# A change to a kernel

A Trainium2 kernel in raw Bass. Each change is traced through the code before it is run; then its result is given, and at the end why.

## The inputs

From the reference program:

~~~python
kernel_name = 'mk_gnn_preln_d1_gnn_r8_0468a0'
_drawn_inputs = setup_inputs
def setup_inputs(seed: int=0):
    np.random.seed(seed)
    _w = jnp.asarray
    def _rec_inputs():
        import jax
        import jax.numpy as jnp
        _gk = jax.random.key(seed)
        x = -0.0003713 + 1 * jax.random.normal(jax.random.fold_in(_gk, 1), (12500, 128), jnp.float32)
        _s = jax.random.randint(jax.random.fold_in(_gk, 2), (100000,), 0, 12500, jnp.int32)
        _d = jax.random.randint(jax.random.fold_in(_gk, 3), (100000,), 0, 12500, jnp.int32)
        _loop = jnp.arange(12500, dtype=jnp.int32)
        src = jnp.concatenate([_s, _d, _loop])
        dst = jnp.concatenate([_d, _s, _loop])
        _o = jnp.argsort(dst, stable=True)
        src = src[_o]
        dst = dst[_o]
        return (x, src, dst)
    x, src, dst = _rec_inputs()
    def _L0_gnn_setup():
        import jax, jax.numpy as jnp
        import numpy as np
        N = 12500
        E = 75000
        D_IN = 128
        D = 128
        L = 3
        def gru_cell(m, h, w_ih, w_hh, b_ih, b_hh):
            gi = m @ w_ih.T + b_ih
            gh = h @ w_hh.T + b_hh
            ir, iz, inn = jnp.split(gi, 3, axis=-1)
            hr, hz, hn = jnp.split(gh, 3, axis=-1)
            r = jax.nn.sigmoid(ir + hr)
            z = jax.nn.sigmoid(iz + hz)
            n = jnp.tanh(inn + r * hn)
            return (1.0 - z) * n + z * h
        key = jax.random.key(seed)
        ks = jax.random.split(key, 10)
        s = 1.0 / np.sqrt(D)
        x = jax.random.normal(ks[0], (N, D_IN), dtype=jnp.float32)
        edge_index = jax.random.randint(ks[1], (2, E), 0, N, dtype=jnp.int64)
        lin_w = jax.random.normal(ks[2], (D, D_IN), dtype=jnp.float32) * (1.0 / np.sqrt(D_IN))
        lin_b = jnp.zeros((D,), dtype=jnp.float32)
        weight = jax.random.normal(ks[3], (L, D, D), dtype=jnp.float32) * s
        w_ih = jax.random.normal(ks[4], (3 * D, D), dtype=jnp.float32) * s
        w_hh = jax.random.normal(ks[5], (3 * D, D), dtype=jnp.float32) * s
        b_ih = jnp.zeros((3 * D,), dtype=jnp.float32)
        b_hh = jnp.zeros((3 * D,), dtype=jnp.float32)
        return {'x': x, 'lin_w': lin_w, 'lin_b': lin_b, 'weight': weight, 'w_ih': w_ih, 'w_hh': w_hh, 'b_ih': b_ih, 'b_hh': b_hh, 'edge_index': edge_index}
    _L0_gnn_all = _L0_gnn_setup()
    _L0_gnn_in = {k: v for k, v in _L0_gnn_all.items() if k in ('lin_w', 'lin_b', 'weight', 'w_ih', 'w_hh', 'b_ih', 'b_hh')}
    del _L0_gnn_all
    return {'x': x, 'src': src, 'dst': dst, 'L0_gnn_lin_w': _L0_gnn_in['lin_w'], 'L0_gnn_lin_b': _L0_gnn_in['lin_b'], 'L0_gnn_weight': _L0_gnn_in['weight'], 'L0_gnn_w_ih': _L0_gnn_in['w_ih'], 'L0_gnn_w_hh': _L0_gnn_in['w_hh'], 'L0_gnn_b_ih': _L0_gnn_in['b_ih'], 'L0_gnn_b_hh': _L0_gnn_in['b_hh']}
def setup_inputs(seed=0):
    import zlib
    import numpy as np
    out = dict(_drawn_inputs(seed))
    spreads = {'L0_gnn_lin_b': (0.0, 0.1), 'L0_gnn_b_ih': (0.0, 0.1), 'L0_gnn_b_hh': (0.0, 0.1)}
    factors = {}
    for name, (base, spread) in spreads.items():
        noise = np.random.default_rng([zlib.crc32(name.encode()), seed]).standard_normal(out[name].shape)
        drawn = base * np.exp(spread * noise) if base else spread * noise
        out[name] = jnp.asarray(drawn.astype(out[name].dtype))
    for name, factor in factors.items():
        out[name] = (out[name] * factor).astype(out[name].dtype)
    return out
~~~

## The kernel

This version passes the check below. Parts that the changes do not touch are left out, as marked.

~~~python
from contextlib import ExitStack
import concourse.bass as bass
from concourse import mybir
P = 128
LAYERS = 3
EPS = 1e-5
TN = 256
TB = TN // P
QC = 4
QE = QC * P
W = 36
SQ = 26
DQ = 12
GQ = SQ - DQ
HB = 7
SLW = 256
RW = 2 * HB * W
RING = 4
PIECES = 3
MW = PIECES * P
ABUF = 3
UBUF = 2
HALVES = 2
SUBLOW = (0, 0, 11, 19)
# ... lines 25 to 35 stand in the diff
MARGIN = 2.5
TILE_SPACING = (2, 1, 1)
XW = 32
STATES = 3
PTN = 512
PTB = PTN // P
PRO = 5
# ... lines 43 to 48 left out
F16 = mybir.dt.float16
F32R = mybir.dt.float32r
DVE_E = mybir.EngineType.DVE
# ... lines 52 to 56 left out
def gated_graph_layers(nc, x, src, dst, lin_wT, lin_b, weight, w_ihT, w_hhT, b_ih, b_hh, out, messages, plain, states,
                       counts):
    NPAD = x.shape[0]
    NT = out.shape[0] // TN
    NODES = NT * TN
    NB = NODES // P
    ROUNDS = NB // (2 * HB)
    SLICES = 2 * ROUNDS
    PASSES = NPAD // (PTN * PRO)
    NQ = src.shape[1] // QC
    NSB = NQ // SQ
    AGG = NODES + W
    assert NPAD % (PTN * PRO) == 0 and NQ % SQ == 0 and out.shape[0] % TN == 0 and NB % (2 * HB) == 0
    assert NPAD >= NODES and NT <= P and NQ <= 512 and PASSES >= 2
    GSB = GQ // 2
    G_STEPS = NSB * GSB
    KD = int(NSB * FIRST_DENSE)
    KG = NSB - KD
    TURN = KG * SQ // 2
    STEPS = [TURN + KD * GSB, G_STEPS, G_STEPS]
    STEP0 = [0, STEPS[0], STEPS[0] + G_STEPS]
    TOTAL = sum(STEPS)
    BUILDS = NSB * DQ
    BUILD_ROUNDS = BUILDS * ROUNDS
    PARTS = NB // (2 * HB)
    BUILD_ORDER = list(range(KG, NSB)) + list(range(KG))
    DENSE_OF = [list(range(KG, NSB)), list(range(NSB)), list(range(NSB))]
    DENSE0 = [0, KD, KD + NSB]
    DENSE_FROM = [TURN, 0, 0]
    def quads_of(layer, s):
        if layer == 0 and s < TURN:
            return 2 * s, 2 * s + 1
        i = s - DENSE_FROM[layer]
        first = SQ * (DENSE_OF[layer][0] + i // GSB) + DQ + 2 * (i % GSB)
# ... lines 91 to 104 stand in the diff
        k, offset = last // SQ, last % SQ
        i = k - DENSE_OF[layer][0]
# ... lines 107 to 113 stand in the diff
        free = 0
        for t in range(NT):
            s = max(ready_after(layer, t) + 1, free)
            at[s] = t
            free = s + (TILE_SPACING[layer] if s < DENSE_FROM[layer] else 1)
        return at
    TILES_AT = [schedule(layer) for layer in range(LAYERS)]
    TILES_LAST = [{STEPS[layer] + TILE_SPACING[layer] * t: t for t in range(NT)} for layer in range(LAYERS)]
    def low_lag(layer, s):
        return 3 if s < DENSE_FROM[layer] else 2
    def low_tile(layer, tiles_at, s, lag):
        return tiles_at[s - lag] if s - lag in tiles_at and low_lag(layer, s - lag) == lag else None
    def all_steps(layer, tiles_at):
# ... lines 127 to 150 stand in the diff
        for where, blocks in sorted(blocks_at.items()):
            for d in blocks:
                v, b = d // HB, d % HB
                for j, (_, last) in enumerate(UNITS):
# ... lines 155 to 161 stand in the diff
            if layer and not ahead:
                where = max(where, (layer, 0))
# ... lines 164 to 178 stand in the diff
        def sem(name):
            return ctx.enter_context(nc.semaphore(name))
        aggT = sb("aggT", [P, AGG])
        ST0 = NB * P * 4
        XP = NPAD * 4
        DI = NQ * QC * 4
        DI0 = XP + 8 * P
        PB = max(ST0 + ABUF * DQ * SLW * 2, DI0 + DI + 16 * NQ + 4 * RW + 4 * NQ)
        region = sb("messages_region", [P, PB // 4])
# ... lines 188 to 207 left out
        psum = ctx.enter_context(nc.psum_tensor("psum", [P, 8, PTN], F32))
# ... lines 209 to 222 left out
        def half_at(reg, byte, n, dt):
            return reg[:, byte // 4:byte // 4 + n // 2].bitcast(dt)
# ... lines 225 to 260 left out
        keys = f32_at(region, DI0, DC)
        los = f32_at(region, DI0 + 4 * DC, DC)
        split_i = i32_at(region, EX0, DC)
        XB = NB * sum(SUBW) * 2
        xs = [[half_at(region, b * XB + NB * sum(SUBW[:c]) * 2, NB * SUBW[c], BF16)
               for c in range(QC)] for b in range(2)]
        iota_x = half_at(region, 2 * XB, XIOTA, F16)
        LO0 = 2 * XB + 2 * XIOTA
# ... lines 269 to 277 stand in the diff
        xx = half_at(temps, 2 * TN * 4, QC * RW, BF16).rearrange("p (c w) -> p c w", w=RW)
        xlo = half_at(temps, 2 * TN * 4 + QC * RW * 2, QC * P, BF16).rearrange("p (c w) -> p c w", w=P)
        assert QC * RW * 2 + QC * P * 2 <= 5 * TN * 4
        xcount = f32_at(temps, 8 * TN * 4, RW)
        m32 = xres
        bn = sb("bn", [P, PRO * PTB, 6])
# ... lines 284 to 325 left out
        s_sum = sem("step_summed")
        s_add = sem("gathered_sums_added")
# ... lines 328 to 335 left out
        s_zero = sem("sums_cleared")
# ... lines 337 to 341 left out
        s_left = sem("messages_left_psum")
# ... lines 343 to 349 left out
        s_res = [sem(f"pieces_loaded_{i}") for i in range(PARTS)]
# ... lines 351 to 354 left out
        s_bld = sem("round_counted")
        s_ev = sem("counts_left_psum")
        s_ast = [sem(f"counts_stored_{b}") for b in range(EVSLOTS)]
        s_al = [sem(f"counts_loaded_{b}") for b in range(ABUF)]
        s_dense = sem("dense_units_used")
# ... lines 360 to 362 left out
        s_dadd = sem("superblock_sums_added")
# ... lines 364 to 366 left out
        s_xA0 = sem("extra_counts_in_psum")
        s_xA = sem("extra_counts_ready")
        s_xd = sem("extra_rounds_applied")
        s_xdone = sem("extra_windows_of_layer_done")
        s_xadd = sem("extra_window_added")
        GATE_R, GATE_Z = psum[:, 0, 0:TN], psum[:, 0, TN:2 * TN]
# ... lines 373 to 379 stand in the diff
            return ap.rearrange("p (b d) -> p b d", d=P)
        def staggered(*stages, between=None):
            for step in range(PRO + len(stages) - 1):
                if step == PRO and between:
                    between()
                for k, stage in enumerate(stages):
                    if 0 <= step - k < PRO:
                        stage(step - k)
# ... lines 388 to 392 left out
        def unit_used(engine, w):
            if w >= 0:
                engine.wait_ge(s_dense, w + 1)
# ... lines 396 to 400 left out
        def _(sp):
            for i in range(PASSES):
                sp.dma_start(blocks(xp[:, i * PRO * PTN:(i + 1) * PRO * PTN]), tile_rows(x, i * PRO * PTN, PRO * PTN)
                             ).then_inc(s_xl[i], 16)
                if i == 0:
                    sp.dma_start(lin, lin_wT).then_inc(s_w, 16)
                    sp.dma_start(bias[:, 6:7], lin_b).then_inc(s_w, 16)
                    sp.dma_start(wmsg0, weight[0]).then_inc(s_w, 16)
                    for k in range(1, LAYERS):
                        sp.dma_start(wmsg[:, (k - 1) * P:k * P], weight[k]).then_inc(s_w, 16)
                    sp.dma_start(wih[:], w_ihT).then_inc(s_w, 16)
                    sp.dma_start(whh[:], w_hhT).then_inc(s_w, 16)
                    sp.dma_start(bias[:, 0:3], b_ih).then_inc(s_w, 16)
                    sp.dma_start(bias[:, 3:6], b_hh).then_inc(s_w, 16)
            sp.dma_start(dst_i, dst).then_inc(s_dstl, 16)
            sp.dma_start(edge_src[:], src).then_inc(s_src, 16)
            for i in range(PASSES):
                def h0_out(s):
                    t = i * PRO + s
                    sp.wait_ge(s_h0, t + 1)
                    sp.dma_start(states[:, t * PTN:(t + 1) * PTN], h0[:, s, :]).then_inc(s_h0T[s], 16)
                def m0_out(s):
                    t = i * PRO + s
                    sp.wait_ge(s_p320, t + 1)
                    sp.dma_start(tile_rows(plain[0], t * PTN, PTN), blocks(m0[:, s, :])).then_inc(s_plain0[s], 16)
                    sp.wait_ge(s_p30, t + 1)
                    sp.dma_start(tile_rows(messages[0], t * PTN, PTN), pc0[:, s]).then_inc(s_m0st[s], 16)
                staggered(h0_out, m0_out)
            sp.wait_ge(s_late, 1)
            sp.dma_start(plan[0:1, 1, 0:NT], needed[0:NT, :].bitcast(I32)).then_inc(s_laterow, 16)
            def messages_in(layer, i):
                sp.dma_start(res[:, 2 * HB * i:2 * HB * (i + 1), :],
                             tile_rows(plain[layer], 2 * HB * P * i, 2 * HB * P)).then_inc(s_res[i], 16)
            def counts_in(v):
                used, j = v // SLICES, v % SLICES
                k = DENSE_OF[0][used] if used < KD else (used - KD) % NSB
# ... lines 437 to 449 stand in the diff
                    if v % 2 and v // 2 < PARTS:
                        i = v // 2
                        if layer:
                            sp.wait_ge(s_low, UN * (first - SLICES + 2 * i + 2))
                            sp.wait_ge(s_plain, 16 * ((layer - 1) * NT + min(NT, 2 * HB * P * (i + 1) // TN)))
                        messages_in(layer, i)
                    counts_in(first + v)
        @block.gpsimd
        def _(pool):
# ... lines 459 to 462 left out
            nc.gpsimd.iota(iota_i, [[1, RW]], base=0, channel_multiplier=0).then_inc(s_const, 1)
            nc.gpsimd.iota(group_i, [[1, NQ]], base=1, channel_multiplier=0).then_inc(s_const, 1)
            nc.gpsimd.iota(xhi_i[:, 0:1], [[0, 1]], base=TN, channel_multiplier=TN).then_inc(s_const, 1)
            nc.gpsimd.memset(eps, EPS).then_inc(s_const, 1)
            nc.gpsimd.memset(aggT[:, BORROWED:AGG], 0.0).then_inc(s_agg0, 1)
            for t in range(PASSES * PRO):
                s, b = t % PRO, t % PRO % 4
                pool.wait_ge(s_r10, t + 1)
                nc.gpsimd.tensor_copy(pc0[:, s, :, P:2 * P], blocks(r10[:, b, :])).then_inc(s_p20, 1)
# ... lines 472 to 479 left out
            for layer in range(LAYERS):
                if layer:
                    pool.wait_ge(s_mst, 16 * NT * layer)
# ... lines 483 to 492 left out
        def flag_value(engine, which):
            _, values = nc.values_load_multi_w_load_instructions(
# ... lines 495 to 498 left out
        def _(act):
            act.wait_ge(s_const, 6)
            act.wait_ge(s_w, 16 * (7 + LAYERS - 1))
# ... lines 502 to 505 left out
            for i in range(PASSES):
                def relu_of(s):
                    act.wait_ge(s_xT, i * PRO + s + 1)
                    nc.scalar.activation(u[:, s, :], psum[:, s % 2, :], ACT.Relu).then_inc(s_u, 1)
# ... lines 510 to 515 left out
                def top_of(s):
# ... lines 517 to 519 left out
                    nc.scalar.copy(pc0[:, s, :, 0:P], blocks(psum[:, 4 + s % 4, :])).then_inc(s_p10, 1)
                    if i:
                        act.wait_ge(s_plain0[s], 16 * i)
                    nc.scalar.copy(m0[:, s, :], psum[:, 4 + s % 4, :]).then_inc(s_p320, 1)
# ... lines 524 to 530 left out
            def state_tile_in(g):
# ... lines 532 to 534 left out
                if layer:
                    act.wait_ge(s_hst, 16 * (g - NT + 1))
                act.dma_start(hbuf[g % STATES], states[:, t * TN:(t + 1) * TN]).then_inc(s_hl[g % STATES], 16)
# ... lines 538 to 546 left out
            def candidate(layer, t):
# ... lines 548 to 550 left out
                if layer < LAYERS - 1:
                    nc.scalar.activation(blocks(aggT[:, t * TN:(t + 1) * TN]),
                                         ident[:].unsqueeze(1).to_broadcast([P, TB, P]), ACT.Copy, scale=0.0
                                         ).then_inc(s_zero, 1)
                else:
                    act.wait_ge(s_left, g)
                    act.wait_ge(s_plain, 16 * NT * (LAYERS - 1))
                    act.dma_start(blocks(xres), tile_rows(x, t * TN)).then_inc(s_xres, 16)
            def top_piece(layer, t):
# ... lines 560 to 563 left out
                act.dma_start(states[:, t * TN:(t + 1) * TN], hnew).then_inc(s_hst, 16)
                act.wait_ge(s_m, g + 1)
                act.wait_ge(s_plain, 16 * g)
                nc.scalar.copy(m32, MSG).then_inc(s_m32, 1)
                act.wait_ge(s_mst, 16 * g)
                nc.scalar.copy(pc[:, :, 0:P], blocks(MSG)).then_inc(s_p1, 1)
                act.wait_ge(s_m32, g + 1)
                act.dma_start(tile_rows(plain[layer + 1], t * TN), blocks(m32)).then_inc(s_plain, 16)
            def middle_piece(layer, t):
                g = layer * NT + t
                if layer < LAYERS - 1:
                    act.wait_ge(s_left, g + 1)
                    nc.scalar.copy(pc[:, :, P:2 * P], blocks(r1)).then_inc(s_p2, 1)
            def store(layer, t):
                g = layer * NT + t
                if layer < LAYERS - 1:
                    act.wait_ge(s_p3, g + 1)
                    act.dma_start(tile_rows(messages[layer + 1], t * TN), pc[:]).then_inc(s_mst, 16)
                else:
                    act.wait_ge(s_left, g + 1)
                    act.dma_start(tile_rows(out, t * TN), blocks(mst)).then_inc(s_outst, 16)
            def widen(w):
                v = w // UN
                cols = slice(*(W * b for b in UNITS[w % UN]))
                if w % UN == 0:
                    act.wait_ge(s_al[v % ABUF], 16 * (v // ABUF + 1))
                unit_used(act, w - UBUF * UN)
                nc.scalar.copy(wide_counts[:, v % UBUF, :, cols], stage[v % ABUF][:, :, cols]).then_inc(s_wide, 1)
            def step_begin(layer, tiles_at, s):
                if s - 1 in tiles_at:
                    candidate(layer, tiles_at[s - 1])
                if s - 2 in tiles_at:
                    top_piece(layer, tiles_at[s - 2])
                if s in tiles_at:
                    gates(layer, tiles_at[s])
            def step_end(layer, tiles_at, s, units):
                if s - 2 in tiles_at:
                    middle_piece(layer, tiles_at[s - 2])
                for w in units.get((layer, s), ()):
                    widen(w)
# ... lines 604 to 626 stand in the diff
                    layer_steps(layer, TILES_AT[layer], units_and_sums(AHEAD, True)[0])
            act.end_ifs()
            with act.If(general > 0):
                for layer in range(LAYERS):
                    layer_steps(layer, TILES_LAST[layer], units_and_sums(BEHIND, False)[0])
            act.end_ifs()
            act.wait_ge(s_outst, 16 * NT)
        @block.tensor
        def _(pe):
            pe.wait_ge(s_w, 16 * (7 + LAYERS - 1))
            pe.wait_ge(s_const, 2)
            for i in range(PASSES):
                def bank_read(count, s):
                    if s >= 2:
                        pe.wait_ge(count, i * PRO + s - 1)
                    elif i:
                        pe.wait_ge(count, i * PRO - (s == 1))
# ... lines 644 to 679 left out
            def next_messages(layer, t):
                g = layer * NT + t
                pe.wait_ge(s_h, g + 1)
                pe.wait_ge(s_left, g)
                for b in range(TB):
                    cols = slice(b * P, (b + 1) * P)
                    if layer == LAYERS - 1:
                        mm = nc.tensor.transpose(MSG[:, cols], hnew[:, cols], ident[:])
                    else:
                        mm = nc.tensor.matmul(MSG[:, cols], hnew[:, cols], wmsg[:, layer * P:(layer + 1) * P],
                                              start=True, stop=True)
                mm.then_inc(s_m, 1)
            def gate_products(layer, t, s, summed, general):
                g = layer * NT + t
                if g:
                    pe.wait_ge(s_z, g)
# ... lines 696 to 703 stand in the diff
                for gate, bank, alone in ((0, GATE_R, False), (1, GATE_Z, False), (2, GATE_IN, True)):
                    nc.tensor.matmul(bank, wih[:, gate * P:(gate + 1) * P], nodes, start=alone, stop=True,
                                     skip_group_check=not alone).then_inc(s_gate, 1)
            def rows_ready(n):
                pe.wait_ge(s_oh, n + 1)
                if n >= 2:
                    pe.wait_ge(s_add, 2 * (n - 1))
                pe.wait_ge(s_rows[n % RING], 16 * 2 * QC * (n // RING + 1))
            def sum_chunk(n, i):
                h, c = i // QC, i % QC
                for k in range(PIECES):
                    mm = nc.tensor.matmul(window(n, h), rows[:, n % RING, i, k * P:(k + 1) * P],
                                          onehot[:, n % 3, i, :], start=(c == 0 and k == 0),
                                          stop=(c == QC - 1 and k == PIECES - 1))
                if i == 2 * QC - 1:
                    mm.then_inc(s_sum, 1)
# ... lines 720 to 728 stand in the diff
                    mm = nc.tensor.matmul(by_block[:, :, SUBLOW[c]:SUBLOW[c] + SUBW[c]], blocks_oh[j % 2][:, c, :],
                                          x_round, start=(k == 0), stop=True, skip_group_check=(k > 0))
                mm.then_inc(s_bld, 1)
            def dense_block(d):
                kg, b = d // NB, d % NB
                v = d // HB
                unit = next(j for j, (_, last) in enumerate(UNITS) if d % HB < last)
                w = UN * v + unit
                if d % HB == UNITS[unit][0]:
# ... lines 738 to 744 stand in the diff
                for half in range(HALVES):
                    mm = nc.tensor.matmul(psum[:, 6 + kg % 2, 0:DQ * W],
                                          halves[:, v % UBUF, b % HB, half * P:(half + 1) * P],
                                          wide_counts[:, v % UBUF, :, cols], start=(b == 0 and half == 0),
                                          stop=(b == NB - 1 and half == HALVES - 1))
                if d % HB == UNITS[unit][1] - 1:
                    mm.then_inc(s_dense, 1)
# ... lines 752 to 754 left out
            def extra_windows(layer, wide):
                with pe.If(wide > 0):
                    for i in range(PARTS):
                        pe.wait_ge(s_res[i], 16 * (layer + 1))
                    pe.wait_ge(s_dadd, DQ * (DENSE0[layer] + len(DENSE_OF[layer])))
                    with pe.Fori(0, NQ) as q:
                        windows = pe.value_load(plan[0:1, 1, bass.ds(q, 1)], min_val=0, max_val=NODES // XW + 2)
                        with pe.If(windows > 0):
                            with pe.Fori(0, windows):
                                for i in range(ROUNDS):
# ... lines 765 to 771 left out
                                    for b in range(2 * HB):
                                        mm = nc.tensor.matmul(
                                            psum[:, 7, 0:W], res[:, 2 * HB * i + b, :], xcount[:, b * W:(b + 1) * W],
                                            start=(i == 0 and b == 0), stop=(i == ROUNDS - 1 and b == 2 * HB - 1))
                                    mm.then_inc(s_xd, 1)
                        pe.end_ifs()
                pe.end_ifs()
            pe.wait_ge(s_flags, 1)
# ... lines 780 to 785 stand in the diff
                        extra_windows(layer, wide)
                    if s < STEPS[layer]:
                        rows_ready(n)
                        for i in range(2 * QC):
                            sum_chunk(n, i)
                    if s - 2 in tiles_at:
                        next_messages(layer, tiles_at[s - 2])
                    if s in tiles_at:
                        gate_products(layer, tiles_at[s], s, summed, wide is not None)
                    if s < STEPS[layer] and layer == 0:
                        for r in range(rounds_by(s), rounds_by(s + 1)):
                            count_round(r)
                    for d in blocks_at.get((layer, s), ()):
                        dense_block(d)
# ... lines 800 to 809 left out
        def _(dve):
# ... lines 811 to 857 left out
            dve.wait_ge(s_w, 16 * (7 + LAYERS - 1))
# ... lines 859 to 893 left out
            nc.vector.tensor_reduce(needed[0:NT, :], needs[0:NT, :], AX_X, ALU.max).then_inc(s_plan, 1)
            nc.vector.tensor_scalar(tile_bound, tile_bound, NQ / NODES, MARGIN, ALU.mult, ALU.add).then_inc(s_plan, 1)
            dve.wait_ge(s_plan, 9 + QC)
            nc.vector.tensor_tensor(needed[0:NT, :], needed[0:NT, :], tile_bound[0:NT, :], ALU.is_gt).then_inc(s_late, 1)
# ... lines 898 to 908 left out
            nc.vector.tensor_reduce(small[0:1, 13:14], plan[0:1, 1, 0:NT].bitcast(F32), AX_X, ALU.max).then_inc(s_plan, 1)
# ... lines 910 to 929 left out
            for c in range(QC):
                nc.vector.scalar_tensor_tensor(chunk_of(keys, c, DQ), chunk_of(split_i, c, DQ), float(SUBW[c]),
                                               chunk_of(edge_rel[:], c, SQ), ALU.mult, ALU.add).then_inc(s_keys, 1)
# ... lines 933 to 935 left out
            general = flag_value(DVE_E, 1)
# ... lines 937 to 944 left out
            def extra_windows(layer, wide):
                with dve.If(wide > 0):
                    if layer:
                        dve.wait_ge(s_zero, NT * layer)
                        dve.wait_ge(s_plain, 16 * NT * layer)
                    with dve.Fori(0, NQ) as q:
                        windows = dve.value_load(plan[0:1, 1, bass.ds(q, 1)], min_val=0, max_val=NODES // XW + 2)
                        with dve.If(windows > 0):
                            low = dve.value_load(plan[0:1, 0, bass.ds(q, 1)], min_val=0, max_val=NODES - 1)
# ... lines 954 to 968 left out
                            with dve.Fori(0, windows):
# ... lines 970 to 976 left out
                                for i in range(ROUNDS):
# ... lines 978 to 984 left out
                                    nc.vector.tensor_copy(xcount, psum[:, 6, 0:RW]).then_inc(s_xA, 1)
                                dve.reg_add(all_rounds, rounds_done, 1)
                                dve.wait_ge(s_xd, dve.snap(all_rounds))
                                cols = aggT[:, bass.ds(dve.snap(extra_low, min_val=0, max_val=NODES), W)]
                                nc.vector.tensor_tensor(cols, cols, psum[:, 7, 0:W], ALU.add).then_inc(s_xadd, 1)
# ... lines 990 to 994 left out
            def lows_of(first, count):
                _, values = nc.values_load_multi_w_load_instructions(
                    plan[0:1, 0, first:first + count], [DVE_E], min_val=0, max_val=NODES - 1,
                    skip_runtime_bounds_check_because=ON_CHIP)
                return values
            def make_onehot(layer, s, n):
                if n >= 3:
                    dve.wait_ge(s_sum, n - 2)
                first = quads_of(layer, s)[0]
# ... lines 1004 to 1008 left out
            def add_step(layer, s, n, summed):
                first = quads_of(layer, s)[0]
# ... lines 1011 to 1014 left out
                elif (s - DENSE_FROM[layer]) % GSB % 2 == 0:
                    for k, value in enumerate(lows_of(first, min(4, SQ - first % SQ))):
                        lows[first + k] = value
                dve.wait_ge(s_sum, n + 1)
                if s == 0 and layer:
                    dve.wait_ge(s_zero, NT * layer)
                if dense_done(summed, layer, s):
                    dve.wait_ge(s_dadd, dense_done(summed, layer, s))
                for h, q in enumerate(quads_of(layer, s)):
                    cols = aggT[:, bass.ds(lows[q], W)]
# ... lines 1025 to 1040 stand in the diff
                                                ).then_inc(s_dadd, 1)
            def first_rest(layer, t):
                g = layer * NT + t
                if layer < LAYERS - 1:
                    dve.wait_ge(s_p1, g + 1)
                    dve.wait_ge(s_m32, g + 1)
                    nc.vector.tensor_tensor(blocks(r1), blocks(MSG), pc[:, :, 0:P], ALU.subtract).then_inc(s_left, 1)
                else:
# ... lines 1049 to 1052 left out
                    nc.vector.tensor_tensor(mst, MSG, xres, ALU.add).then_inc(s_left, 1)
# ... lines 1054 to 1068 left out
            def blend_state(layer, g):
# ... lines 1070 to 1075 left out
                if g:
                    dve.wait_ge(s_m, g)
                    dve.wait_ge(s_hst, 16 * min(g, NT * (LAYERS - 1)))
# ... lines 1079 to 1081 left out
            def block_onehot(j):
                if j >= 2:
                    dve.wait_ge(s_bld, ROUNDS * (j - 1))
# ... lines 1085 to 1096 left out
            def counting_buffers():
                for k in range(-(-XIOTA // RW)):
                    wide_by = min(RW, XIOTA - k * RW)
                    nc.vector.tensor_scalar(iota_x[:, k * RW:k * RW + wide_by], iota_hi[:, 0:wide_by],
                                            float(k * RW), None, ALU.add).then_inc(s_xiota, 1)
                for b in range(EVSLOTS):
                    nc.vector.memset(ev[b], 0.0).then_inc(s_pad, 1)
                dve.wait_ge(s_xiota, -(-XIOTA // RW))
# ... lines 1105 to 1115 left out
            def split(w):
                v = w // UN
                used, j = v // SLICES, v % SLICES
                layer = max(l for l in range(LAYERS) if DENSE0[l] <= used)
                first, last = UNITS[w % UN]
                if used == DENSE0[layer] and j % 2 == 0 and w % UN == 0:
                    dve.wait_ge(s_res[j // 2], 16 * (layer + 1))
                unit_used(dve, w - UBUF * UN)
                whole = res[:, HB * j + first:HB * j + last, :]
                high, low = (halves[:, v % UBUF, first:last, half * P:(half + 1) * P] for half in range(HALVES))
                nc.vector.tensor_copy(high, whole).then_inc(s_high, 1)
                dve.wait_ge(s_high, w + 1)
# ... lines 1128 to 1133 stand in the diff
                        extra_windows(layer, wide)
                        dve.sem_inc(s_xdone, 1)
                    if s < STEPS[layer]:
                        add_step(layer, s, n, summed)
                    if layer == 0 and s == BUILD_FROM - 1:
                        counting_buffers()
                    if s < STEPS[layer] and n + 2 < TOTAL:
                        later = layer if s + 2 < STEPS[layer] else layer + 1
                        make_onehot(later, n + 2 - STEP0[later], n + 2)
                    tile_phases(layer, tiles_at, s)
                    if layer == 0 and s < STEPS[0]:
                        for j in range(quads_by(s), quads_by(s + 1)):
# ... lines 1146 to 1158 stand in the diff
            dve.end_ifs()
            with dve.If(general > 0):
                wide = flag_value(DVE_E, 0)
                for layer in range(LAYERS):
                    layer_steps(layer, TILES_LAST[layer], BEHIND, wide)
            dve.end_ifs()
def kernel(x, src, dst, L0_gnn_lin_w, L0_gnn_lin_b, L0_gnn_weight, L0_gnn_w_ih, L0_gnn_w_hh, L0_gnn_b_ih,
# ... lines 1166 to 1198 left out
    args = {n: nc.dram_tensor(f"in_{n}", a.shape, mybir.dt.from_np(a.dtype), kind="ExternalInput").ap()
            for n, a in arrays.items()}
    args["messages"] = [nc.dram_tensor(f"messages_{i}", (tiles if i else whole, MW), BF16, kind="Internal").ap()
                        for i in range(LAYERS)]
    args["plain"] = [nc.dram_tensor(f"plain_{i}", (tiles if i else whole, D), F32, kind="Internal").ap()
                     for i in range(LAYERS)]
    args["states"] = nc.dram_tensor("states", (P, whole), F32, kind="Internal").ap()
    args["counts"] = nc.dram_tensor("counts", (edges // unit, tiles // (HB * P), P, DQ, SLW), F16, kind="Internal").ap()
    args["out"] = nc.dram_tensor("out_rows", (tiles, D), F32, kind="ExternalOutput").ap()
# ... lines 1208 to 1210 left out
~~~

## The check

Each version is built for the chip and then run in the instruction-level simulator with its race detector on. The run must end, and the outputs must be finite and agree with the reference within bounds. A version can fail by a data race, a semaphore race, a deadlock, NaN or inf, wrong values, a read of memory that it has not written, or a refusal by the build. The simulator fills memory that was never written with NaN and refuses most reads of bytes that still belong to an earlier tile.

## Change 1, to the kernel above

~~~diff
--- before.py
+++ after.py
@@ -25,11 +25,14 @@
 SUBW = (12, 19, 17, 17)
 SUBORDER = (1, 3, 0, 2)
 EVSLOTS = 8
-COUNT_BANKS = (6, 7, 1)
+PAIR_BANKS = (4, 6)
 UNITS = ((0, 2), (2, 4), (4, 7))
 UN = len(UNITS)
-LEAD = 5
+HEAD = 28
+LEAD = 98
+FINISH = 3
 TAIL_SPARE = 4
+ADD_GROUPS = 4
 FIRST_DENSE = 3 / 8
 BUILD_FROM = 6
 BUILD_SPARE = 2
@@ -91,14 +94,30 @@
         return first, first + 1
     def rounds_by(s):
         last = TURN - BUILD_SPARE
-        return min(max(s - BUILD_FROM, 0) * BUILD_ROUNDS // (last - BUILD_FROM), BUILD_ROUNDS)
+        return min(2 * (max(s - BUILD_FROM, 0) * BUILD_ROUNDS // (last - BUILD_FROM) // 2), BUILD_ROUNDS)
     def quads_by(s):
         done = rounds_by(s)
         return 0 if done == 0 else min((done - 1) // ROUNDS + 2, BUILDS)
+    PAIRS = BUILD_ROUNDS // 2
+    assert BUILD_ROUNDS % 2 == 0
+    def pair_stores(pair):
+        return 1 if 2 * pair // ROUNDS == (2 * pair + 1) // ROUNDS else 2
+    def stored(pair):
+        return 16 * sum(pair_stores(p) for p in range(pair % EVSLOTS, pair + 1, EVSLOTS))
     STEP_BLOCKS = 2 * HB
     assert NB == GSB * STEP_BLOCKS and UBUF * HB == STEP_BLOCKS
     def bound(t):
         return NQ / NODES * TN * (t + 1) + MARGIN
+    def own_blocks(layer, s, lead):
+        first = NB * DENSE0[layer]
+        count = NB * len(DENSE_OF[layer])
+        if s < DENSE_FROM[layer]:
+            return first + lead
+        steps = STEPS[layer] - DENSE_FROM[layer] - (FINISH if lead else 0)
+        return first + lead + min(-(-(count - lead) * (s + 1 - DENSE_FROM[layer]) // steps), count - lead)
+    def needed_quads(layer, t):
+        last = min(NQ, int(bound(t)) + 1) - 1
+        return DQ * max(DENSE0[layer] + last // SQ - DENSE_OF[layer][0] + 1, DENSE0[layer])
     def ready_after(layer, t):
         quads = min(NQ, int(bound(t)) + 1)
         last = quads - 1
@@ -107,7 +126,9 @@
         if i < 0:
             return last // 2
         begun = DENSE_FROM[layer] + i * GSB
-        dense = begun + GSB - 1 - (LEAD if layer else 0)
+        lead, spread = (LEAD, ADD_GROUPS - 1) if layer else (0, 0)
+        blocks = NB * (DENSE0[layer] + i + 1)
+        dense = next(s for s in range(-1, STEPS[layer]) if own_blocks(layer, s, lead) >= blocks) + spread
         return max(begun - 1 if offset < DQ else begun + (offset - DQ) // 2, dense)
     def schedule(layer):
         at = {}
@@ -127,24 +148,25 @@
         return range(max(tiles_at) + 1 + low_lag(layer, max(tiles_at)))
     def dense_blocks(ahead):
         at, d = {}, 0
-        ends = [NB * (DENSE0[layer] + len(DENSE_OF[layer])) for layer in range(LAYERS)]
         for layer in range(LAYERS):
+            lead = LEAD if ahead and layer else 0
+            end = NB * (DENSE0[layer] + len(DENSE_OF[layer]))
+            if lead:
+                at[layer, -1] = range(d, d + HEAD)
+                d += HEAD
+                assert d == NB * DENSE0[layer] + lead
+            step_of = {t: step for step, t in TILES_AT[layer].items()}
             for s in all_steps(layer, TILES_AT[layer]):
-                end = ends[layer]
-                if s < DENSE_FROM[layer]:
-                    continue
-                if ahead and layer < LAYERS - 1:
-                    step_of = {t: step for step, t in TILES_AT[layer].items()}
-                    for i in range(PARTS - 1):
-                        if s < step_of[min(NT, 2 * HB * P * (i + 2) // TN) - 1] + TAIL_SPARE:
-                            break
-                        end = ends[layer] + 2 * HB * (i + 1)
-                elif s >= STEPS[layer]:
-                    break
-                now = min(d + STEP_BLOCKS, max(d, end))
-                at[layer, s] = range(d, now)
-                d = now
-        assert d == ends[-1]
+                now = own_blocks(layer, s, lead)
+                if ahead and layer < LAYERS - 1 and now == end and s >= STEPS[layer] - FINISH:
+                    parts = 0
+                    while parts < PARTS - 2 and s >= step_of[2 * HB * P * (parts + 2) // TN - 1] + TAIL_SPARE:
+                        parts += 1
+                    now = min(max(d, end) + STEP_BLOCKS, max(d, end + parts * 2 * HB))
+                    now = min(now, end + LEAD - HEAD)
+                at[layer, s] = range(d, max(d, now))
+                d = max(d, now)
+        assert d == NB * (DENSE0[-1] + NSB)
         return at
     def units_and_sums(blocks_at, ahead):
         left, done, summed, order = {}, {}, {}, []
@@ -155,7 +177,10 @@
                     if b == last - 1:
                         done[UN * v + j] = where
                 if d % NB == NB - 1:
-                    summed[d // NB] = where
+                    groups = ADD_GROUPS if ahead and where[0] else 1
+                    for g in range(groups):
+                        summed.setdefault((where[0], where[1] + g), []).append(
+                            (d // NB, range(g * DQ // groups, (g + 1) * DQ // groups)))
         for w in range(UN * SLICES * (DENSE0[-1] + NSB)):
             where = done[w - UBUF * UN] if w >= UBUF * UN else (0, TURN - 1)
             layer = max(l for l in range(LAYERS) if DENSE0[l] <= w // (UN * SLICES))
@@ -164,15 +189,13 @@
             left.setdefault(where, []).append(w)
         return left, summed
     AHEAD, BEHIND = dense_blocks(True), dense_blocks(False)
-    for layer in range(LAYERS):
-        for s, t in TILES_AT[layer].items():
-            last = min(NQ, int(bound(t)) + 1) - 1
-            kg = DENSE0[layer] + last // SQ - DENSE_OF[layer][0]
-            assert last // SQ < DENSE_OF[layer][0] or units_and_sums(AHEAD, True)[1][kg] < (layer, s)
     def added(layer, s):
         return 2 * (STEP0[layer] + min(s, STEPS[layer]))
     def dense_done(summed, layer, s):
-        return DQ * sum(1 for where in summed.values() if where < (layer, s))
+        return sum(len(quads) for where, adds in summed.items() for _, quads in adds if where < (layer, s))
+    for layer in range(LAYERS):
+        for s, t in TILES_AT[layer].items():
+            assert needed_quads(layer, t) <= dense_done(units_and_sums(AHEAD, True)[1], layer, s)
     with ExitStack() as ctx:
         def sb(name, shape, dt=F32):
             return ctx.enter_context(nc.sbuf_tensor(name, shape, dt))
@@ -269,9 +292,9 @@
         blocks_oh = [half_at(region, LO0 + b * QC * P * 2, QC * P, BF16
                              ).rearrange("p (c w) -> p c w", w=P) for b in range(2)]
         EV0 = LO0 + 2 * QC * P * 2
-        ev = [half_at(region, EV0 + b * 2 * SLW * 2, 2 * SLW, F16).rearrange("p (s w) -> p s w", w=SLW)
+        ev = [half_at(region, EV0 + b * 4 * SLW * 2, 4 * SLW, F16).rearrange("p (s w) -> p s w", w=SLW)
               for b in range(EVSLOTS)]
-        assert EV0 + EVSLOTS * 2 * SLW * 2 <= ST0
+        assert EV0 + EVSLOTS * 4 * SLW * 2 <= ST0
         outside = real_dst
         span = needs[0:1, :]
         span_i = group_i[0:1, :]
@@ -373,7 +396,7 @@
         GATE_HN, GATE_IN = psum[:, 2, 0:TN], psum[:, 2, TN:2 * TN]
         MSG = psum[:, 3, 0:TN]
         def window(n, q):
-            return psum[:, 4 + n % 2, q * W:(q + 1) * W]
+            return psum[:, 3, TN + (2 * (n % 2) + q) * W:TN + (2 * (n % 2) + q + 1) * W]
         def tile_rows(dram, row0, n=TN):
             return dram[row0:row0 + n, :].rearrange("(b p) d -> p b d", p=P)
         def blocks(ap):
@@ -437,13 +460,16 @@
                 if v >= ABUF:
                     sp.wait_ge(s_wide, UN * (v - ABUF + 1))
                 sp.dma_start(stage[v % ABUF], counts[k, j]).then_inc(s_al[v % ABUF], 16)
-            for r in range(BUILD_ROUNDS):
-                j, i = r // ROUNDS, r % ROUNDS
-                sp.wait_ge(s_ev, r + 1)
-                sp.dma_start(counts[BUILD_ORDER[j // DQ], 2 * i:2 * i + 2, :, j % DQ, :].rearrange("s p w -> p s w"),
-                             ev[r % EVSLOTS]).then_inc(s_ast[r % EVSLOTS], 16)
-            for b in range(EVSLOTS):
-                sp.wait_ge(s_ast[b], 16 * len(range(b, BUILD_ROUNDS, EVSLOTS)))
+            for p in range(PAIRS):
+                sp.wait_ge(s_ev, p + 1)
+                rounds = 2 // pair_stores(p)
+                for half in range(pair_stores(p)):
+                    j, i = (2 * p + half) // ROUNDS, (2 * p + half) % ROUNDS
+                    sp.dma_start(counts[BUILD_ORDER[j // DQ], 2 * i:2 * (i + rounds), :, j % DQ, :
+                                        ].rearrange("s p w -> p s w"),
+                                 ev[p % EVSLOTS][:, 2 * half:2 * (half + rounds), :]).then_inc(s_ast[p % EVSLOTS], 16)
+            for p in range(PAIRS - EVSLOTS, PAIRS):
+                sp.wait_ge(s_ast[p % EVSLOTS], stored(p))
             for layer in range(LAYERS):
                 first = DENSE0[layer] * SLICES
                 for v in range(len(DENSE_OF[layer]) * SLICES):
@@ -604,23 +630,26 @@
                 for lag in (3, 2):
                     if low_tile(layer, tiles_at, s, lag) is not None:
                         store(layer, low_tile(layer, tiles_at, s, lag))
-            def evacuate(r):
-                act.wait_ge(s_bld, r + 1)
-                if r >= EVSLOTS:
-                    act.wait_ge(s_ast[r % EVSLOTS], 16 * (r // EVSLOTS))
-                nc.scalar.copy(ev[r % EVSLOTS][:, :, 0:HB * W],
-                               psum[:, COUNT_BANKS[r % 3], 0:RW].rearrange("p (s w) -> p s w", w=HB * W)).then_inc(s_ev, 1)
+            def evacuate(p):
+                act.wait_ge(s_bld, 2 * p + 2)
+                if p >= EVSLOTS:
+                    act.wait_ge(s_ast[p % EVSLOTS], stored(p - EVSLOTS))
+                first = PAIR_BANKS[p % 2]
+                nc.scalar.copy(ev[p % EVSLOTS][:, :, 0:HB * W].rearrange("p (r s) w -> p r s w", s=2),
+                               psum[:, first:first + 2, 0:RW].rearrange("p r (s w) -> p r s w", w=HB * W)).then_inc(s_ev, 1)
             state_tile_in(0)
             state_tile_in(1)
             act.wait_ge(s_flags, 1)
             general = flag_value(mybir.EngineType.Activation, 1)
             act.wait_ge(s_pad, EVSLOTS)
             def layer_steps(layer, tiles_at, units):
+                for w in units.get((layer, -1), ()):
+                    widen(w)
                 for s in all_steps(layer, tiles_at):
                     step_begin(layer, tiles_at, s)
                     if layer == 0 and s < STEPS[0]:
-                        for r in range(rounds_by(s), rounds_by(s + 1)):
-                            evacuate(r)
+                        for p in range(rounds_by(s) // 2, rounds_by(s + 1) // 2):
+                            evacuate(p)
                     step_end(layer, tiles_at, s, units)
             with act.If(general < 1):
                 for layer in range(LAYERS):
@@ -696,8 +725,9 @@
                     pe.wait_ge(s_npre, g)
                 state_products(g)
                 pe.wait_ge(s_add, added(layer, s))
-                if dense_done(summed, layer, s):
-                    pe.wait_ge(s_dadd, dense_done(summed, layer, s))
+                quads = dense_done(summed, layer, s) if general else needed_quads(layer, t)
+                if quads:
+                    pe.wait_ge(s_dadd, quads)
                 if general:
                     pe.wait_ge(s_xdone, layer + 1)
                 nodes = aggT[:, t * TN:(t + 1) * TN]
@@ -720,9 +750,9 @@
             def count_round(r):
                 j, i = r // ROUNDS, r % ROUNDS
                 pe.wait_ge(s_x, j + 1)
-                if r >= len(COUNT_BANKS):
-                    pe.wait_ge(s_ev, r + 1 - len(COUNT_BANKS))
-                by_block = psum[:, COUNT_BANKS[r % 3], 0:RW].rearrange("p (b w) -> p b w", w=W)
+                if r >= 4:
+                    pe.wait_ge(s_ev, r // 2 - 1)
+                by_block = psum[:, PAIR_BANKS[r // 2 % 2] + r % 2, 0:RW].rearrange("p (b w) -> p b w", w=W)
                 for k, c in enumerate(SUBORDER):
                     n = 2 * HB * SUBW[c]
                     x_round = xs[j % 2][c][:, n * i:n * (i + 1)].rearrange("p (b w) -> p b w", w=SUBW[c])
@@ -738,7 +768,7 @@
                     pe.wait_ge(s_wide, w + 1)
                     pe.wait_ge(s_low, w + 1)
                 if d == 0:
-                    pe.wait_ge(s_ev, BUILD_ROUNDS)
+                    pe.wait_ge(s_ev, PAIRS)
                 if b == 0 and kg >= 2:
                     pe.wait_ge(s_dadd, DQ * (kg - 1))
                 cols = slice((b % HB) * W, (b % HB + 1) * W)
@@ -780,6 +810,8 @@
             general = flag_value(mybir.EngineType.PE, 1)
             def layer_steps(layer, tiles_at, blocks_at, wide=None):
                 _, summed = units_and_sums(blocks_at, wide is None)
+                for d in blocks_at.get((layer, -1), ()):
+                    dense_block(d)
                 for s in all_steps(layer, tiles_at):
                     n = STEP0[layer] + s
                     if wide is not None and s == STEPS[layer]:
@@ -1025,16 +1057,17 @@
                     if n or h:
                         dve.wait_ge(s_add, 2 * n + h)
                     nc.vector.tensor_tensor(cols, cols, window(n, h), ALU.add).then_inc(s_add, 1)
-            def add_superblock(layer, kg, s):
+            def add_superblock(layer, kg, quads, s):
                 k = DENSE_OF[0][kg] if kg < KD else (kg - KD) % NSB
-                dve.wait_ge(s_dense, UN * SLICES * (kg + 1))
+                if quads[0] == 0:
+                    dve.wait_ge(s_dense, UN * SLICES * (kg + 1))
+                if layer:
+                    dve.wait_ge(s_zero, NT * layer)
                 dve.wait_ge(s_add, added(layer, s + 1))
-                for half in range(2):
-                    count = DQ // 2
-                    values = lows_of(SQ * k + half * count, count)
-                    for j in range(count):
-                        q = half * count + j
-                        cols = aggT[:, bass.ds(values[j], W)]
+                for part in (quads[:len(quads) // 2], quads[len(quads) // 2:]) if len(quads) > 6 else (quads,):
+                    values = lows_of(SQ * k + part[0], len(part))
+                    for low, q in zip(values, part):
+                        cols = aggT[:, bass.ds(low, W)]
                         if kg or q:
                             dve.wait_ge(s_dadd, DQ * kg + q)
                         nc.vector.tensor_tensor(cols, cols, psum[:, 6 + kg % 2, q * W:(q + 1) * W], ALU.add
@@ -1128,6 +1161,10 @@
                 nc.vector.tensor_tensor(low, whole, high.bitcast(F32), ALU.subtract).then_inc(s_low, 1)
             def layer_steps(layer, tiles_at, blocks_at, wide=None):
                 units, summed = units_and_sums(blocks_at, wide is None)
+                for w in units.get((layer, -1), ()):
+                    split(w)
+                for kg, quads in summed.get((layer, -1), ()):
+                    add_superblock(layer, kg, quads, -1)
                 for s in all_steps(layer, tiles_at):
                     n = STEP0[layer] + s
                     if wide is not None and s == STEPS[layer]:
@@ -1146,13 +1183,10 @@
                             quad_onehot(j)
                     if s in tiles_at:
                         gate_n(layer * NT + tiles_at[s])
-                    ended = [kg for kg, where in summed.items() if where == (layer, s)]
                     for w in units.get((layer, s), ()):
-                        while ended and UN * SLICES * (ended[0] + 1) <= w - UBUF * UN:
-                            add_superblock(layer, ended.pop(0), s)
                         split(w)
-                    for kg in ended:
-                        add_superblock(layer, kg, s)
+                    for kg, quads in summed.get((layer, s), ()):
+                        add_superblock(layer, kg, quads, s)
             with dve.If(general < 1):
                 for layer in range(LAYERS):
                     layer_steps(layer, TILES_AT[layer], AHEAD)
~~~

### Trace

1. Hunks in order.
- Constants: `PAIR_BANKS = (4, 6)`, `HEAD = 28`, `LEAD = 98`, `FINISH = 3`, `ADD_GROUPS = 4`.
- `rounds_by` becomes even; new `PAIRS`, `pair_stores`, `stored`, `own_blocks`, `needed_quads`.
- `ready_after`, `dense_blocks`: new schedule, with a step -1 for layers 1 and 2.
- `summed` becomes step → list of (kg, quads); `dense_done` counts quads; new assert.
- `ev` grows to 4*SLW a slot.
- `window` moves from banks 4 and 5 to bank 3, columns from TN.
- SP stores per pair on `s_ev`, `s_ast`.
- ACT `evacuate(p)` reads two banks; `widen` at step -1.
- PE: gate wait on `s_dadd`, banks of `count_round`, `s_ev` waits, blocks at step -1.
- DVE: `add_superblock` in groups with an `s_zero` wait; the early-add loop is removed.

2. Sizes. With NT = 49 (12544 rows): NB = 98 = GSB*STEP_BLOCKS = 7*14, ROUNDS = 7, SLICES = 14, PARTS = 7. 212500 edges give 416 quads of 512, so NSB = 16, KD = 6, KG = 10, TURN = 130, BUILD_ROUNDS = 192*7 = 1344, PAIRS = 672.

3. What does bank 3 now hold? `MSG = psum[:, 3, 0:TN]` is columns 0..255. `window(n, q)` starts at 256 + (2*(n%2)+q)*36: even n uses 256..327, odd n uses 328..399. All lie inside 512 columns and are disjoint from MSG. Both step parities and MSG now share one bank, on all 128 partitions. Before, consecutive steps used banks 4 and 5.

4. Is PE's write of step n ordered against DVE's read of step n-1? PE `rows_ready(n)` waits `s_oh >= n+1`, `s_add >= 2*(n-1)` and `s_rows`. DVE `add_step(n)` waits `s_sum >= n+1`, then reads `window(n, h)` twice, each with `then_inc(s_add, 1)`.
- n = 0: PE writes 256..327 and raises `s_sum` to 1. DVE step 0 reads these columns.
- n = 1: no `s_add` wait, since n < 2. `s_oh >= 2` is presumably met by one-hots made before the loop, because step s makes one-hot n+2; that prologue is left out. PE can write 328..399 while DVE reads 256..327.
- n = 2: `s_add >= 2` means only the adds of step 0 are done. One-hot 2 is made in DVE's step 0, after `add_step(0)` and before `add_step(1)`. PE's sums of step 2 are free to overlap the reads of step 1.
- n = 50: `s_add >= 98` covers step 48. One-hot 50 comes from DVE's step 48. Step 49's reads are unordered against PE's 24 matmuls.
- Steps 0 to 5 have no tiles and no counting (`BUILD_FROM = 6`), so no other printed wait orders them.

The Trainium skill, page "PSUM — Partial Sum Buffer", states that two engines on one bank and quadrant at once raise `PSUM_COLLISION`, disjoint columns included, and that guarding goes by bank. This is a TensorE write and a VectorE read of bank 3 with no order, from step 1 of layer 0 on.

5. MSG against the windows. ACT `nc.scalar.copy(m32, MSG)` waits `s_m >= g+1`, and DVE `first_rest` reads MSG. PE's next `sum_chunk` waits for neither `s_m32`, `s_p1` nor `s_left`; only `next_messages` waits `s_left`. ACT's MSG read is also unordered against DVE's window read. These are further conflicts on bank 3, met once tiles begin.

6. Do written-bits corrupt values in bank 3? Each window's 12 matmuls are contiguous on PE, with `start` on the first. The same page says the flag clears bits, not data. Finished windows and MSG are only read afterwards, and the MSG matmuls each use `start=True, stop=True`. No open group is interrupted, so the values survive.

7. Counting banks. Round r uses `PAIR_BANKS[r//2 % 2] + r%2`: rounds 0..4 take banks 4, 5, 6, 7, 4. Round 4 waits `s_ev >= 1`, which is pair 0 evacuated from banks 4 and 5. Round 6 waits `s_ev >= 2`. Round 1343 waits 670, pair 669, the previous user of bank 7. `evacuate(p)` waits `s_bld >= 2p+2`. The first dense block writes bank 6 after `s_ev >= PAIRS`. The source view is [P,2,2,252], with the bank step equal to 512 elements inside one tensor row, and the destination matches. Reuse is closed by these waits.

8. Stores. Pair 0 is rounds 0,1: one DMA of 4 slices. Pair 3 is rounds 6,7, j = 0 and 1: two DMAs, slices 12:14 from `ev[:, 0:2]` and slices 0:2 from `ev[:, 2:4]`. `stored(3) = 32`, and `evacuate(11)` waits for 32, the full count of both. The slot's next DMA needs `s_ev >= 12`, so no later increment fills that wait. The final loop covers p = 664..671, all eight slots. The memset covers the whole enlarged `ev`.

9. Space of `ev`. XB = 98*65*2 = 12740, twice 25480; `blocks_oh` 2048; `ev` 16384; sum 43912 plus 2*XIOTA against ST0 = 50176. XIOTA is left out; the assert holds up to 3132.

10. Schedule asserts. In layer 0's tail `now` is capped at `end + 70`, and `parts` is capped at 5, giving 70. Tile 48 is needed for parts = 5 (index 14*128*6//256 - 1 = 41, so tile 41 rather than 48). The condition is step_of[41] + 4, well inside the steps that run to tile 48 plus lag. Past `end`, d climbs by at most 14 a step, and steps 171 to 175 take it to `end + 70`; HEAD adds 28 to give 98 = lead. Layer 2 ends at 98*38, since `own_blocks` caps at first + count. The `needed_quads` assert follows from `ready_after` adding `spread` = 3 and the schedule adding 1; when the quad need lies in the lead superblock, the adds sit at steps -1..2 and the tile at step 3 or later.

11. Step -1. Block 97 of the first superblock ends at (layer, -1), so group 0 is added there. It waits `s_dense >= 42*(kg+1)`, `s_zero >= NT*layer` and `s_add >= added(layer, 0)`, all produced by the previous layer or by step -1 blocks. Units w that depend on `done` at (layer, -1) are lifted by lines 162-163 only when not ahead, so they are split at step -1 before the add. DVE can block in `split` on a PE block that waits `s_dadd >= DQ*(kg-1)`; that count concerns adds a full superblock earlier, about seven steps back, against a spread of four. No cycle is found in the printed lines.

12. Weighing. Counting, stores and schedule close on printed waits. Bank 3 is left unguarded: PE writes one parity while DVE reads the other from the first gather steps, and ACT's MSG reads add more later. The addresses are disjoint, so the remaining doubt is whether the detector treats conflicts by bank; the expected first failure is a PSUM bank conflict on bank 3.

Verdict before the run: it fails with a data race (chance of passing: 22 in 100).

### Result

The version failed with a data race.

~~~text
PsumBankConflict: PSUM bank conflict (core 0): DVE READ(psum) and the earlier PE WRITE(psum) both use PSUM bank 3, partitions 0-31, and nothing orders them: the earlier instruction is PE instruction #277 and engine DVE is only synchronized with PE instructions through #253.
Prior Instruction I-31158 :  PE Matmult out=[dt.float32@psum_set+1900:[[4096, 128], [1, 36]]] in=[dt.bfloat16@onehot_set+540:[[864, 128], [1, 36]], dt.bfloat16@ring_region_set+6016:[[12288, 128], [1, 128]]] start_tensor_calc=False stop_tensor_calc=True tile_size=(128, 128) tile_position=(0, 0)  update:S[step_summed]++1
Current Instruction I-95709 : DVE TensorTensor out=[dt.float32@aggT_set:R[DVE_tmp_95712][[12580, 128], [1, 36]]] in=[dt.float32@aggT_set:R[DVE_tmp_95712][[12580, 128], [1, 36]], dt.float32@psum_set+1792:[[4096, 128], [1, 36]]] op=AluOpType.add  update:S[gathered_sums_added]++1
~~~

## Trying a fix

Step 4 found it: `psum_set+1792` is `window(0, 0)`, read by DVE, and `+1900` is `window(1, 1)`, written by PE instruction #277, 24 matmuls past #253. Windows need a bank apart from `MSG`, with each step's sums waiting for the preceding step's adds.

~~~diff
--- before.py
+++ after.py
@@ -397,5 +397,5 @@
         MSG = psum[:, 3, 0:TN]
         def window(n, q):
-            return psum[:, 3, TN + (2 * (n % 2) + q) * W:TN + (2 * (n % 2) + q + 1) * W]
+            return psum[:, 1, q * W:(q + 1) * W]
         def tile_rows(dram, row0, n=TN):
             return dram[row0:row0 + n, :].rearrange("(b p) d -> p b d", p=P)
@@ -737,6 +737,6 @@
             def rows_ready(n):
                 pe.wait_ge(s_oh, n + 1)
-                if n >= 2:
-                    pe.wait_ge(s_add, 2 * (n - 1))
+                if n >= 1:
+                    pe.wait_ge(s_add, 2 * n)
                 pe.wait_ge(s_rows[n % RING], 16 * 2 * QC * (n // RING + 1))
             def sum_chunk(n, i):
~~~

Bank 1, which the change freed from counting, now holds only windows in the steps. `s_add >= 2 * n` orders PE's writes after the reads of step n-1, and `s_sum` orders the reverse; `MSG` keeps bank 3. No wait cycle shows: DVE's `add_step` of step n-1 needs nothing from PE's step n. Bank 1's prologue reads likely finish first, through `s_u` and the gathered rows. A later fault in the new dense schedule remains the main risk. Chance of passing: 77 in 100.

The patched version passed the check.

The run confirms that the fault is closed, though the patched version was not run on a chip. Neither hunk was tested alone. "Windows need" that wait only while they share one bank, and a bank apart from `MSG` only while no waits order the accesses to the two. PE's sums lose their overlap with the preceding step's adds, which is more order than needed once banks 4 and 5 are free after counting. Bank 1 holding "only windows", the prologue's order and `add_step`'s needs partly rest on left-out lines.

## Why change 1 failed

The rule, from the Trainium skill, page "PSUM — Partial Sum Buffer": two engines on one bank and quadrant at once collide, even on disjoint columns. Before the change, `4 + n % 2` put neighbouring steps in different banks, so a wait that lagged two steps sufficed.

A chip would be harmed wherever the two accesses overlap in time: by that page, status 1004 and, mostly, some wrong data for the reader (not run).

The trace in hindsight. The forecast before the change's run was right. Step 4 decided it with its case n = 1, and the result settles the doubt of step 12: the detector goes by bank. Step 4's case n = 50 is not shown: in step 49 PE's `count_round(483)` waits `s_x >= 70`, and DVE reaches `quad_onehot(69)` only after `add_step(49)`, so step 49's reads come before PE's sums of step 50 if the left-out lines raise `s_x` there, as they appear to. Step 10's "Tile 48 is needed" is false, as its own parenthesis shows: the tile is 41. Step 4 rested on the left-out one-hot prologue, step 2 on inferred sizes (the message's row of 12580 confirms 12544 + 36), and step 9 on the left-out XIOTA. Step 11's finding of no cycle covers the printed lines only. The `MSG` conflicts of step 5 were not reached in the failing run; the patched version takes the windows out of bank 3, which removes them.

To carry over. When a change packs alternating PSUM buffers into one bank, check that any two accesses to one bank and quadrant by different engines among TensorE, VectorE and ScalarE are ordered, reads against reads included. A wait that lags two steps suffices by itself only while the parities sit in different banks or quadrants.
